# A change to a kernel

A Trainium2 kernel in raw Bass. Each change is traced through the code before it is run; then its result is given, and at the end why.

## The inputs

From the reference program:

~~~python
kernel_name = 'mk_hybrid_d1_jaxref_r8_40dc5c'
~~~

The reference program's inputs, by name, type and shape:

~~~text
L0_attn_a_x: float32 [2, 1024, 128]
L0_attn_a_W: float32 [384, 128]
L0_attn_a_b: float32 [384]
L0_attn_b_norm_w: float32 [128]
L0_attn_b_w_q: float32 [128, 1024]
L0_attn_b_w_k: float32 [128, 1024]
L0_attn_b_w_v: float32 [128, 1024]
L0_attn_b_w_out: float32 [1024, 128]
L0_attn_b_scorer_w: float32 [128, 1]
L0_attn_b_scorer_b: float32 [1]
L0_ffn_weight_q: int8 [128, 128]
L0_ffn_weight_scale: float32 [128]
L0_ffn_bias: float32 [128]
~~~

## The kernel

This version passes the check below. Parts that the changes do not touch are left out, as marked.

~~~python
from contextlib import ExitStack
import concourse.bass as bass
from concourse import mybir
F32 = mybir.dt.float32
BF16 = mybir.dt.bfloat16
I32 = mybir.dt.int32
U32 = mybir.dt.uint32
ALU = mybir.AluOpType
ACT = mybir.ActivationFunctionType
X = mybir.AxisListType.X
P = 128
BATCH, SEQ, DIM = 2, 1024, 128
TILES = SEQ // P
NT = BATCH * TILES
BANK = 512
HEADS_A, HD_A = 16, 8
QUAD = 4
# ... lines 18 to 23 left out
HEADS_B, HD_B = 16, 64
PAIRS = HEADS_B // 2
PICKED = 32
KEYS = P + PICKED
MAX_UNITS = []
# ... lines 29 to 33 left out
for _c in range(SEQ // BANK):
    for _j in range(4 * (_c + 1)):
        _lo = max(BANK * _c, P * _j)
        _w = BANK * (_c + 1) - _lo
        PROB_GROUPS.append((_c, _j, _lo, _w, max(1, min(QUAD, BANK // _w))))
PROB_UNITS = []
for _g, (_c, _j, _lo, _w, _n) in enumerate(PROB_GROUPS):
    PROB_UNITS += [(_g, h, _n) for h in range(0, QUAD, _n)]
NG, NU = len(PROB_GROUPS), len(PROB_UNITS)
DIAG = [_j * P >= BANK * _c for _c, _j, *_ in PROB_GROUPS]
UNITS_OF = [[u for u, x in enumerate(PROB_UNITS) if x[0] == g] for g in range(NG)]
MASKED = [u for u, x in enumerate(PROB_UNITS) if DIAG[x[0]]]
def order_of_step():
    cols = [(PROB_GROUPS[g][3]) * n for g, _, n in PROB_UNITS]
    total, at, items, done = sum(cols), 0, [], []
    for u, c in enumerate(cols):
# ... lines 50 to 52 left out
    for g in range(NG):
        items.append((done[UNITS_OF[g][-1]] + SCORE_LAG + WEIGH_LAG, 1, "weigh", g))
# ... lines 55 to 63 left out
STEP = order_of_step()
PROB_SLOTS = NU // 2
SCORE_BANKS = 3
def last_in_bank(u):
    bank = u % SCORE_BANKS
    if u >= SCORE_BANKS:
        return u - SCORE_BANKS
    return max(v for v in range(2 * NU) if v % SCORE_BANKS == bank) - 2 * NU
# ... lines 72 to 85 left out
def build(nc, x, w, b, norm_w, w_q, w_k, w_v, w_out, scorer_w, scorer_b, ffn_w, ffn_s, ffn_b, out):
# ... lines 87 to 91 left out
    with ExitStack() as whole:
        def keep(name, shape, dt):
            return whole.enter_context(nc.sbuf_tensor(name, shape, dt))
        PS = whole.enter_context(nc.psum_tensor("PS", [P, 8, BANK], F32))
# ... lines 96 to 105 left out
def project_a(nc, PS, xs, ident, identb, causal, xv, w, b, q_dram, k_dram, v_dram):
    with ExitStack() as ctx:
# ... lines 108 to 178 left out
        def _(dve):
# ... lines 180 to 184 left out
            for i in range(BATCH):
                for k in range(2):
                    dve.wait_ge(q_ready, 2 * i + k + 1)
                    dve.tensor_scalar(qk[:, 0, i, BANK * k:BANK * (k + 1)], PS[:, 5, :], bcol[:, 0:1],
# ... lines 189 to 204 left out
        def _(act):
# ... lines 206 to 213 left out
            for i in range(BATCH):
                for k in range(2):
                    act.wait_ge(hT_ready, 2 * i + k + 1)
                    act.activation(hT[:, i, BANK * k:BANK * (k + 1)], PS[:, 1 + 2 * i + k, :], ACT.Copy).then_inc(hT_copied, 1)
            for i in range(BATCH):
                for k in range(2):
                    act.wait_ge(k_ready, 2 * i + k + 1)
                    act.activation(qk[:, 1, i, BANK * k:BANK * (k + 1)], PS[:, 6, :], ACT.Identity,
# ... lines 222 to 229 left out
        def _(pe):
# ... lines 231 to 242 left out
            for i in range(BATCH):
                for k in range(2):
# ... lines 245 to 247 left out
                    pe.matmul(PS[:, 5, :], wT[:, 0], hT[:, i, BANK * k:BANK * (k + 1)], start=True, stop=True).then_inc(q_ready, 1)
                    pe.wait_ge(k_taken, n)
                    pe.matmul(PS[:, 6, :], wT[:, 1], hT[:, i, BANK * k:BANK * (k + 1)], start=True, stop=True).then_inc(k_ready, 1)
                    pe.wait_ge(v_taken, 4 * n)
                    for t in range(4):
                        mm = pe.matmul(PS[:, 7, P * t:P * (t + 1)], hT[:, i, BANK * k + P * t:BANK * k + P * (t + 1)], wT[:, 2],
# ... lines 254 to 270 left out
def attend_a(nc, PS, ident, identb, causal, q_dram, k_dram, v_dram, o_dram):
    with ExitStack() as ctx:
# ... lines 273 to 276 left out
        q1 = sb("q1", [P, 2, QUAD, SEQ], BF16)
        k1 = sb("k1", [P, 2, QUAD, SEQ], BF16)
# ... lines 279 to 281 left out
        probs = sb("probs", [P, PROB_SLOTS, BANK], F32)
        ob = sb("ob", [P, 2, BANK], F32)
# ... lines 284 to 293 left out
        scored, exped, masked, summed = sem("scored"), sem("exped"), sem("masked"), sem("summed")
# ... lines 295 to 313 left out
        def _(sp):
            for n in range(2):
                sp.sem_inc(o_out[n], 16 * START)
                sp.sem_inc(rows_loaded[n], 16 * START)
            sp.wait_ge(ones_made, 2)
            load_stacks(sp, 0, 0, q1, k1, max_loaded[0])
# ... lines 320 to 322 left out
            load_stacks(sp, 0, 1, q1, k1, max_loaded[1])
# ... lines 324 to 329 left out
            def step(i, par, more_max, more_prob):
                q = i * 2 + par
                if more_max:
                    sp.wait_ge(max_scored, q * MAX_SLOTS + MAX_SLOTS)
                    sp.sem_inc(sp_met, 1)
                    load_stacks(sp, i + 1, par, q1, k1, max_loaded[par])
                if more_prob:
                    sp.wait_ge(summed, q * NG + START)
                    sp.sem_inc(sp_met, 1)
                    load_stacks(sp, i + par, 1 - par, q2, k2, prob_loaded[1 - par])
                    load_v(sp, i + par, 1 - par)
                for c in range(2):
                    if c == 1 and more_prob:
                        load_rows(i + par, 1 - par)
                    sp.wait_ge(o_copied, q * 2 + c + 1 + START)
                    sp.sem_inc(sp_met, 1)
                    sp.dma_start(o_dram[par, bass.ds(i, 1), :, BANK * c:BANK * (c + 1)].rearrange("g p n -> p (g n)"),
                                 ob[:, c]).then_inc(o_out[c], 16)
            with sp.Fori(0, GROUPS - 1) as i:
                step(i, 0, True, True)
                step(i, 1, True, True)
            step(GROUPS - 1, 0, False, True)
            step(GROUPS - 1, 1, False, False)
# ... lines 353 to 355 left out
        def _(pool):
            for n, (buf, value) in enumerate(((q1, 0.0), (k1, 0.0), (q2, 0.0), (k2, 1.0))):
# ... lines 358 to 360 left out
            def step(i, par):
                for n, u in enumerate(MASKED):
                    g, h0, nh = PROB_UNITS[u]
                    w = PROB_GROUPS[g][3]
                    s = (NU * par + u) % PROB_SLOTS
                    pool.wait_ge(exped, i * (2 * NU) + NU * par + u + 1 + CREDIT)
                    pool.sem_inc(pool_met, 1)
                    v = probs[:, s, 0:nh * w].rearrange("p (h w) -> p h w", h=nh)[:, :, 0:P]
                    pool.affine_select(out=v, in_=v, compare_op=ALU.is_ge, fill=zero, base=0,
                                       pattern=[[0, nh], [1, P]], channel_multiplier=-1).then_inc(masked, 1)
            with pool.Fori(0, GROUPS - 1) as i:
                step(i, 0)
                step(i, 1)
            step(GROUPS - 1, 0)
            step(GROUPS - 1, 1)
        @block.vector
        def _(dve):
            dve.sem_inc(max_drained, MCREDIT)
            def maxima(i, par):
                q = i * 2 + par
                for k, (t, h0, nh) in enumerate(MAX_UNITS):
                    s = (MAX_SLOTS * par + k) % 2
                    w = P * (t + 1)
                    if w <= BANK:
                        per = min(nh, BANK // w) if t < 2 else 1
                        src = PS[:, 2 * s:2 * s + nh // per, 0:per * w]
                        src = src.rearrange("p b (h w) -> p (b h) w", w=w) if nh // per == 1 or per * w == BANK else src
# ... lines 388 to 390 left out
                    dve.tensor_reduce(neg[:, par, h0:h0 + nh, t], src, X, ALU.max, negate=True).then_inc(max_drained, 1)
# ... lines 392 to 405 left out
                dve.sem_inc(max_drained, 1)
# ... lines 407 to 412 left out
        def _(act):
            act.sem_inc(exped, CREDIT)
            act.sem_inc(o_copied, START)
            def step(i, par):
                q = i * 2 + par
                for u, (g, h0, nh) in enumerate(PROB_UNITS):
                    w = PROB_GROUPS[g][3]
                    at = NU * par + u
                    if at >= PROB_SLOTS:
                        act.wait_ge(summed, i * (2 * NG) + NG * ((at - PROB_SLOTS) // NU) + PROB_UNITS[(at - PROB_SLOTS) % NU][0] + 1 + START)
                    else:
                        act.wait_ge(summed, i * (2 * NG) + START)
                    act.wait_ge(scored, i * (2 * NU) + at + 1)
                    act.activation(probs[:, at % PROB_SLOTS, 0:nh * w], PS[:, 4 + at % SCORE_BANKS, 0:nh * w],
                                   ACT.Exp).then_inc(exped, 1)
                    if u == UNITS_OF[4][3]:
                        copy_out(i, par, 0)
                copy_out(i, par, 1)
# ... lines 431 to 435 left out
            with act.Fori(0, GROUPS - 1) as i:
                step(i, 0)
                step(i, 1)
            step(GROUPS - 1, 0)
            step(GROUPS - 1, 1)
        @block.tensor
        def _(pe):
            pe.sem_inc(summed, START)
            def maximum(i, par, k):
# ... lines 445 to 454 left out
                t, h0, nh = MAX_UNITS[k]
                w = P * (t + 1)
                for n in range(nh):
                    h = h0 + n
                    if w <= BANK:
                        per = BANK // w if t < 2 else 1
                        pieces = [(2 * s + n // per, (n % per) * w, 0, w)]
                    else:
                        pieces = [(2 * s, 0, 0, BANK), (2 * s + 1, 0, BANK, w - BANK)]
                    for bank, at, s0, ws in pieces:
                        last = s0 + ws == w
                        mm = pe.matmul(PS[:, bank, at:at + ws], q1[:, par, h, P * t:P * (t + 1)],
                                       k1[:, par, h, s0:s0 + ws], start=True, stop=not last)
                        if last:
                            mm = pe.matmul(PS[:, bank, at + ws - P:at + ws], identb[:], causal[:], start=False, stop=True)
                mm.then_inc(max_scored, 1)
            def score(i, par, u):
                g, h0, nh = PROB_UNITS[u]
# ... lines 473 to 477 left out
                pe.wait_ge(exped, i * (2 * NU) + last_in_bank(at) + 1 + CREDIT)
                for n in range(nh):
                    mm = pe.matmul(PS[:, 4 + at % SCORE_BANKS, n * w:(n + 1) * w], k2[:, par, h0 + n, P * j:P * (j + 1)],
                                   q2[:, par, h0 + n, lo:lo + w], start=True, stop=True)
                mm.then_inc(scored, 1)
            def weigh(i, par, g):
                q = i * 2 + par
                c, j, lo, w, per = PROB_GROUPS[g]
                last = UNITS_OF[g][-1]
                if DIAG[g]:
                    pe.wait_ge(masked, q * len(MASKED) + MASKED.index(last) + 1)
                else:
                    pe.wait_ge(exped, q * NU + last + 1 + CREDIT)
                if j == 0:
                    pe.wait_ge(o_copied, q * 2 + c + START)
                for h in range(QUAD):
                    u = UNITS_OF[g][h // per]
                    s = (NU * par + u) % PROB_SLOTS
                    mm = pe.matmul(PS[32 * h:32 * (h + 1), 7, lo - BANK * c:BANK], vb[:, par, j, h],
                                   probs[:, s, (h % per) * w:(h % per + 1) * w], start=j == 0, stop=j == 4 * c + 3)
                mm.then_inc(summed, 1)
            def step(i, par, ahead):
                i1, par1 = (i, 1) if par == 0 else (i + 1, 0)
                for what, n in STEP:
                    if what == "score":
                        score(i, par, n)
                    elif what == "weigh":
                        weigh(i, par, n)
                    elif ahead:
                        maximum(i1, par1, n)
            for k in range(MAX_SLOTS):
                maximum(0, 0, k)
            with pe.Fori(0, GROUPS - 1) as i:
                step(i, 0, True)
                step(i, 1, True)
            step(GROUPS - 1, 0, True)
            step(GROUPS - 1, 1, False)
def gather_a(nc, PS, xs, ident, o_dram):
    with ExitStack() as ctx:
# ... lines 517 to 542 left out
        def _(dve):
            for n in range(NT):
                bank = PS[:, n % 8, :].rearrange("p (h d) -> p h d", d=32)
                dve.wait_ge(turned, n + 1)
                dve.reciprocal(inv[:, n], bank[:, :, HD_A]).then_inc(inverted, 1)
                dve.wait_ge(inverted, n + 1)
                dve.tensor_tensor(y[:, n // TILES, n % TILES].rearrange("p (h d) -> p h d", d=HD_A), bank[:, :, 0:HD_A],
# ... lines 550 to 556 left out
def ffn(nc, PS, xs, identb, wq, ws, wb, out):
    with ExitStack() as ctx:
        def sb(name, shape, dt):
            return ctx.enter_context(nc.sbuf_tensor(name + ("_2" if out is not None else "_1"), shape, dt))
        def sem(name):
            return ctx.enter_context(nc.semaphore(name + ("_2" if out is not None else "_1")))
# ... lines 563 to 583 left out
        def _(sp):
            sp.dma_start(w64[:].rearrange("p c w -> p (c w)"), wq.bitcast(I32)).then_inc(w_in, 16)
            sp.dma_start(wsrow[:], over(ws[None], [P, P])).then_inc(w_in, 16)
            sp.dma_start(brow[:], over(wb[None], [P, P])).then_inc(w_in, 16)
            if out is not None:
# ... lines 589 to 654 left out
def attend_b(nc, PS, xs, ident, identb, causal, norm_w, w_q, w_k, w_v, w_out, scorer_w, scorer_b):
    with ExitStack() as ctx:
        def sb(name, shape, dt):
            return ctx.enter_context(nc.sbuf_tensor(name, shape, dt))
        wq = sb("wq", [P, HEADS_B * HD_B], F32)
        wk = sb("wk", [P, HEADS_B * HD_B], F32)
        wv = sb("wv", [P, HEADS_B * HD_B], F32)
# ... lines 662 to 666 left out
        pick_b(nc, PS, xs, ident, causal, norm_w, w_q, w_k, w_v, w_out, scorer_w, scorer_b, wq, wk, wv, wo, hT, masks, kT, vg)
        windows_b(nc, PS, xs, ident, identb, wq, wk, wv, wo, hT, masks, kT, vg)
def pick_b(nc, PS, xs, ident, causal, norm_w, w_q, w_k, w_v, w_out, scorer_w, scorer_b, wq, wk, wv, wo, hT, masks, kT, vg):
    with ExitStack() as ctx:
# ... lines 671 to 681 left out
        scores = sb("scores", [BATCH, SEQ], F32)
        left = sb("left", [BATCH, 2, SEQ], F32)
        top = sb("top", [BATCH, PICKED], F32)
        index = sb("index", [BATCH, PICKED], U32)
# ... lines 686 to 704 left out
        def _(sp):
# ... lines 706 to 710 left out
            for dst, src in ((wk, w_k), (wv, w_v), (wq, w_q)):
# ... lines 712 to 729 left out
        def _(dve):
# ... lines 731 to 742 left out
            chain(dve.tensor_scalar(scores[:], PS[0:BATCH, 4:6, :].rearrange("p b n -> p (b n)"), scb[:, 0:1], None, ALU.add))
            src = scores[:]
            for r in range(PICKED // 8):
                chain(dve.max(top[:, 8 * r:8 * r + 8], src))
                chain(dve.max_index(index[:, 8 * r:8 * r + 8], top[:, 8 * r:8 * r + 8], src))
# ... lines 748 to 750 left out
            dve.tensor_copy(indexf[:], index[:]).then_inc(indexed, 1)
# ... lines 752 to 771 left out
                        "p (g r d) -> p g r d", g=HEADS_B // 4, r=4)[:, :, r]
                    dve.tensor_copy(vg[32 * r:32 * (r + 1), i, :, r, 0:HD_B], src).then_inc(vg_copied, 1)
        @block.scalar
        def _(act):
            for i in range(BATCH):
                layer_norm_act(act, xc[:, i], sq[:, i], st[:, 2, i], i, centred, squared, varied, rooted)
                act.wait_ge(normed, i + 1)
                act.activation(sq[:, i], xn[:, i], ACT.Square).then_inc(squared2, 1)
                act.wait_ge(varied2, i + 1)
                act.activation(st2[:, 2, i], st2[:, 2, i], ACT.Sqrt).then_inc(rooted2, 1)
            act.wait_ge(s_in, 64)
            for i in range(BATCH):
                for k in range(2):
                    act.wait_ge(turned, 2 * i + k + 1)
                    act.activation(hT[:, i, BANK * k:BANK * (k + 1)], PS[:, 2 * i + k, :], ACT.Copy, scale=nw[:, 0:1]).then_inc(copied, 1)
            for i in range(BATCH):
                act.wait_ge(gathered, i + 1)
                act.activation(hg[:, i], over(PS[:, 7, PICKED * i:PICKED * (i + 1)][:, None], [P, 4, PICKED]), ACT.Copy,
                               scale=nw[:, 0:1]).then_inc(hg_copied, 1)
        @block.tensor
        def _(pe):
            for i in range(BATCH):
                pe.wait_ge(rmsed, i + 1)
                for t in range(TILES):
                    mm = pe.transpose(PS[:, 2 * i + t // 4, P * (t % 4):P * (t % 4 + 1)], hn[:, i, t], ident[:])
                    if t % 4 == 3:
                        mm.then_inc(turned, 1)
            pe.wait_ge(copied, 4)
            for k in range(2):
                for i in range(BATCH):
                    mm = pe.matmul(PS[0:BATCH, 4 + k, :], scw[:, i], hT[:, i, BANK * k:BANK * (k + 1)], start=i == 0, stop=i == BATCH - 1)
            mm.then_inc(scored, 1)
            pe.wait_ge(indexed, 1)
            pe.wait_ge(consts, 3)
            for i in range(BATCH):
                mm = pe.matmul(PS[:, 6, PICKED * i:PICKED * (i + 1)], rows[:, i], indexf[:], start=True, stop=True)
            mm.then_inc(spread, 1)
            for i in range(BATCH):
                pe.wait_ge(onehots, i + 1)
                if i:
                    pe.wait_ge(hg_copied, i)
                for t in range(TILES):
                    mm = pe.matmul(PS[:, 7, PICKED * i:PICKED * (i + 1)], hn[:, i, t], onehot[:, i, t], start=t == 0, stop=t == TILES - 1)
                mm.then_inc(gathered, 1)
            pe.wait_ge(hg_copied, BATCH)
            pe.wait_ge(w_in, 64)
            for r in range(PAIRS):
                mm = pe.matmul(PS[:, 0, BATCH * PICKED * r:BATCH * PICKED * (r + 1)], wk[:, P * r:P * (r + 1)], hg[:, :, 0], start=True, stop=True)
            mm.then_inc(kg_ready, 1)
            for i in range(BATCH):
                if i == 1:
                    pe.wait_ge(spread_copied, 1)
                for k in range(2):
                    mm = pe.matmul(PS[:, 2 + 2 * i + k, :], hg[:, i].rearrange("p r g -> p (r g)"), wv[:, BANK * k:BANK * (k + 1)],
                                   start=True, stop=True)
                mm.then_inc(vg_ready, 1)
def windows_b(nc, PS, xs, ident, identb, wq, wk, wv, wo, hT, masks, kT, vg):
    with ExitStack() as ctx:
        def sb(name, shape, dt):
            return ctx.enter_context(nc.sbuf_tensor(name, shape, dt))
        def sem(name):
            return ctx.enter_context(nc.semaphore(name))
        hw = sb("hw", [P, 2, P], F32)
        mw = sb("mw", [P, 2, KEYS], BF16)
        qT = sb("qT", [P, 2, PAIRS, P], F32)
        vw = sb("vw", [P, 2, HEADS_B, HD_B + 1], F32)
        nmax = sb("nmax", [P, 2, HEADS_B], F32)
        pr = sb("pr", [P, 2, HEADS_B, KEYS], F32)
        prg = sb("prg", [P, 2, HEADS_B, PICKED], F32)
        pT = sb("pT", [P, HEADS_B, P], F32)
        pgT = sb("pgT", [P, 4, P], F32)
        inv = sb("binv", [P, 2, HEADS_B], F32)
        o = sb("o", [P, HEADS_B, HD_B], F32)
        oT = sb("boT", [P, PAIRS, P], F32)
        h_in = [sem(f"h_in{i}") for i in range(2)]
        m_in = [sem(f"m_in{i}") for i in range(2)]
        v_ones = sem("v_ones")
        t_ready, t_taken = sem("t_ready"), sem("t_taken")
        s_ready, s_maxed, s_taken, exped = sem("s_ready"), sem("s_maxed"), sem("s_taken"), sem("bexped")
        o_ready, o_inv, o_taken = sem("o_ready"), sem("o_inv"), sem("o_taken")
# ... lines 852 to 869 stand in the diff
                sp.dma_start(hw[:, par], hT[:, par, bass.ds(i * P, P)]).then_inc(h_in[par], 16)
                sp.dma_start(mw[:, par], masks[:, par, bass.ds(i, 1)].rearrange("p o k -> p (o k)")).then_inc(m_in[par], 16)
            load(0, 0)
# ... lines 873 to 879 stand in the diff
                    load(i + 1, par)
            with sp.Fori(0, TILES - 1) as i:
                step(i)
        @block.gpsimd
        def _(pool):
            pool.memset(vw[:, :, :, HD_B:HD_B + 1], 1.0).then_inc(v_ones, 1)
# ... lines 886 to 892 stand in the diff
                per = nh // 2
                full = PS[:, s:s + 2, 0:KEYS * per].rearrange("p b (h k) -> p b h k", h=per)
# ... lines 895 to 902 stand in the diff
                                            ALU.subtract)
                ins.then_inc(s_taken, 1)
            def values(i, par, g):
                n = i * 2 + par
                bank = PS[:, 6 + (NO * par + g) % 2, 0:4 * (HD_B + 1)].rearrange("p (h d) -> p h d", h=4)
# ... lines 908 to 914 stand in the diff
            def output(i, par):
                n = i * 2 + par
# ... lines 917 to 951 stand in the diff
                elif name[0] == "v":
                    ins = act.activation(vw[:, par, 8 * k:8 * k + 8, 0:HD_B], bank.rearrange("p (h d) -> p h d", d=HD_B), ACT.Copy)
                elif name == "pg":
                    act.wait_ge(o_ready, n * NO + OC)
                    ins = act.activation(pgT[:], four, ACT.Copy)
                elif name[0] == "p":
                    ins = act.activation(pT[:, 4 * k:4 * k + 4], four, ACT.Copy)
# ... lines 959 to 1022 stand in the diff
                    for b in range(2):
                        lo = HD_B * b
                        pe.matmul(PS[:, s + b, KEYS * k:KEYS * (k + 1)], qT[lo:lo + HD_B, par, h0 // 2 + k],
                                  kT[lo:lo + HD_B, par, h0 // 2 + k], start=k == 0, stop=False, skip_group_check=True)
                for b in range(2):
                    mm = pe.matmul(PS[:, s + b, 0:KEYS * per], identb[:], over(mw[:, par][:, None], [P, per, KEYS]),
                                   start=False, stop=True, skip_group_check=True)
                mm.then_inc(s_ready, 1)
            def turn_probs(i, par, name):
                bank = item(i, par, name)
                if name == "pg":
                    pe.wait_ge(exped, (i * 2 + par) * 4 + 4)
                for r in range(4):
                    if name == "pg":
                        src = prg[:, par, 4 * r:4 * r + 4].rearrange("p h g -> p (h g)")
                    else:
                        src = pr[:, par, 4 * int(name[1]) + r, 0:P]
                    mm = pe.transpose(bank[:, P * r:P * (r + 1)], src, ident[:])
                mm.then_inc(t_ready, 1)
            def weigh(i, par, g):
                n = i * 2 + par
                bank = PS[:, 6 + (NO * par + g) % 2, 0:4 * (HD_B + 1)]
                pe.wait_ge(o_taken, n * NO + g - 1 + OC)
                pe.wait_ge(t_taken, t_index(i, par, f"p{g}") + 1)
                pe.matmul(bank, pgT[:, g], vg[:, par, g].rearrange("p h d -> p (h d)"), start=True, stop=False, skip_group_check=True)
                for r in range(4):
                    h = 4 * g + r
                    mm = pe.matmul(bank[:, (HD_B + 1) * r:(HD_B + 1) * (r + 1)], pT[:, h], vw[:, par, h], start=False, stop=r == 3,
                                   skip_group_check=True)
                mm.then_inc(o_ready, 1)
            def turn_values(i, par, k):
                n = i * 2 + par
                bank = item(i, par, f"o{k}")
                pe.wait_ge(o_taken, n * NO + 2 * k + 2 + OC)
                for r in range(4):
                    e = 2 * (4 * k + r)
                    mm = pe.transpose(bank[:, P * r:P * (r + 1)], o[:, e:e + 2].rearrange("p h d -> p (h d)"), ident[:])
                mm.then_inc(t_ready, 1)
            def output(i, par):
                n = i * 2 + par
                pe.wait_ge(t_taken, t_index(i, par, "o1") + 1)
                bank = PS[:, 6 + (NO * par + 4) % 2, 0:DIM]
                pe.wait_ge(o_taken, n * NO + 4 - 1 + OC)
# ... lines 1066 to 1101 stand in the diff
def kernel(**inputs):
    import numpy as _np
    import concourse.bacc as _bacc
    from concourse import mybir as _mybir
    from concourse.bass_utils import run_bass_kernel_spmd as _run
    nc = _bacc.Bacc("TRN2", target_bir_lowering=False, num_devices=1)
    arrays, args = {}, []
    for name in _INS:
        a = _np.ascontiguousarray(inputs[name])
        if a.dtype.kind in "iu":
            a = a.astype(_np.int64)
        arrays[f"in_{name}_dram"] = a
        args.append(nc.dram_tensor(f"in_{name}_dram", a.shape, _mybir.dt.from_np(a.dtype), kind="ExternalInput").ap())
    args.append(nc.dram_tensor("out_dram", (BATCH, SEQ, DIM), F32, kind="ExternalOutput").ap())
    build(nc, *args)
    return _run(nc, [arrays], core_ids=[0]).results[0]["out_dram"]
~~~

## The check

Each version is built for the chip and then run in the instruction-level simulator with its race detector on. The run must end, and the outputs must be finite and agree with the reference within bounds. A version can fail by a data race, a semaphore race, a deadlock, NaN or inf, wrong values, a read of memory that it has not written, or a refusal by the build. The simulator fills memory that was never written with NaN and refuses most reads of bytes that still belong to an earlier tile.

## Change 1, to the kernel above

~~~diff
--- before.py
+++ after.py
@@ -852,18 +852,22 @@
         sp_met = sem("bsp_met")
         block = ctx.enter_context(nc.Block())
         UNITS = [(0, 6), (6, 6), (12, 4)]
-        T = {"q0": 0, "q1": 1, "k0": 2, "k1": 3, "v0": 4, "v1": 5, "pg": 6, "p0": 7, "p1": 8, "p2": 9, "p3": 10, "o0": 11, "o1": 12}
-        NTI = len(T)
+        STEP = ["pg", "p0", "s0", "p1", "w0", "s1", "p2", "w1", "p3", "s2", "w2", "w3",
+                "q0", "q1", "o0", "k0", "k1", "o1", "v0", "v1", "out"]
+        PROJECTIONS = ["q0", "q1", "k0", "k1", "v0", "v1"]
+        ITEMS = [name for name in STEP if name[0] in "pqkv" or name in ("o0", "o1")]
+        LAST_ITEMS = [name for name in ITEMS if name not in PROJECTIONS]
+        NTI, T0 = len(ITEMS), 2 * len(PROJECTIONS)
         NO = 5
         OC = 2
-        TC = NTI - 6
-        def t_index(i, par, name, first=False):
-            n = (i * 2 + par) * NTI + T[name] + (TC if first else 0)
-            if T[name] < 6:
-                return n
-            return n + (NTI - 6 if isinstance(i, int) and (i, par) == (TILES - 1, 1) else NTI)
-        def t_bank(par, name, first=False):
-            return 4 + t_index(0, par, name, first) % 2
+        def last(i):
+            return isinstance(i, int) and i == TILES - 1
+        def t_index(i, par, name):
+            if last(i):
+                return T0 + (i * 2) * NTI + par * len(LAST_ITEMS) + LAST_ITEMS.index(name)
+            return T0 + (i * 2 + par) * NTI + ITEMS.index(name)
+        def bank_of(par, name, first):
+            return (t_index(0, par, name) if first is None else first) % 2
         @block.sync
         def _(sp):
             def load(i, par):
@@ -873,7 +877,7 @@
             load(0, 1)
             def step(i):
                 for par in range(2):
-                    sp.wait_ge(t_ready, (i * 2 + par + 1) * NTI)
+                    sp.wait_ge(t_ready, t_index(i, par, "pg") + 1)
                     sp.sem_inc(sp_met, 1)
                     sp.wait_ge(s_ready, (i * 2 + par) * 3 + 3)
                     sp.sem_inc(sp_met, 1)
@@ -886,7 +890,7 @@
         @block.vector
         def _(dve):
             dve.sem_inc(o_taken, OC)
-            def softmax(i, par, u):
+            def softmax(i, par, u, first=False):
                 n = (i * 2 + par) * 3 + u
                 h0, nh = UNITS[u]
                 s = 2 * ((3 * par + u) % 2)
@@ -895,8 +899,8 @@
                 mx = nmax[:, par, h0:h0 + nh].rearrange("p (h b) -> p b h", b=2)
                 dve.wait_ge(s_ready, n + 1)
                 dve.tensor_reduce(mx, full, X, ALU.max).then_inc(s_maxed, 1)
-                if u == 0:
-                    dve.wait_ge(t_ready, (i * 2 + par) * NTI)
+                if u == 0 and not first:
+                    dve.wait_ge(t_ready, T0 + (i * 2 + par - 1) * NTI)
                 dve.wait_ge(s_maxed, n + 1)
                 for b in range(2):
                     ins = dve.tensor_tensor(pr[:, par, h0 + b:h0 + nh:2], full[:, b], over(mx[:, b][:, :, None], [P, per, KEYS]),
@@ -908,7 +912,7 @@
                 dve.wait_ge(o_ready, n * NO + g + 1 + OC)
                 dve.reciprocal(inv[:, par, 4 * g:4 * g + 4], bank[:, :, HD_B]).then_inc(o_inv, 1)
                 if g == 0:
-                    dve.wait_ge(t_ready, n * NTI + NTI)
+                    dve.wait_ge(t_ready, t_index(i, par, "pg"))
                 dve.wait_ge(o_inv, n * 4 + g + 1)
                 dve.tensor_tensor(o[:, 4 * g:4 * g + 4], bank[:, :, 0:HD_B], over(inv[:, par, 4 * g:4 * g + 4, None], [P, 4, HD_B]),
                                   ALU.mult).then_inc(o_taken, 1)
@@ -917,35 +921,35 @@
                 tile = xs[:, par, bass.ds(i, 1)].rearrange("p o c -> p (o c)")
                 dve.wait_ge(o_ready, n * NO + NO + OC)
                 dve.tensor_tensor(tile, tile, PS[:, 6 + (NO * par + 4) % 2, 0:DIM], ALU.add).then_inc(o_taken, 1)
-            def step(i, par, ahead):
+            def step(i, par, ahead=True):
                 i1, par1 = (i, 1) if par == 0 else (i + 1, 0)
-                for g in range(4):
-                    values(i, par, g)
-                if ahead:
-                    softmax(i1, par1, 0)
-                    softmax(i1, par1, 1)
+                for name in ("s0", "w0", "s1", "w1", "s2", "w2", "w3"):
+                    if name[0] == "w":
+                        values(i, par, int(name[1]))
+                    elif ahead:
+                        softmax(i1, par1, int(name[1]))
                 output(i, par)
-                if ahead:
-                    softmax(i1, par1, 2)
             for u in range(3):
-                softmax(0, 0, u)
+                softmax(0, 0, u, first=True)
             with dve.Fori(0, TILES - 1) as i:
-                step(i, 0, True)
-                step(i, 1, True)
-            step(TILES - 1, 0, True)
-            step(TILES - 1, 1, False)
+                step(i, 0)
+                step(i, 1)
+            step(TILES - 1, 0)
+            step(TILES - 1, 1, ahead=False)
         @block.scalar
         def _(act):
-            act.sem_inc(t_taken, TC)
-            def take(i, par, name, first=False):
+            def take(i, par, name, first=None):
                 n = i * 2 + par
-                bank = PS[:, t_bank(par, name, first), :]
+                index = t_index(i, par, name) if first is None else first
+                bank = PS[:, 4 + bank_of(par, name, first), :]
                 four = bank.rearrange("p (r t) -> p r t", r=4)
-                act.wait_ge(t_ready, t_index(i, par, name, first) + 1)
+                act.wait_ge(t_ready, index + 1)
                 k = int(name[-1]) if name != "pg" else 0
+                if name == "q0" and first is None:
+                    act.wait_ge(s_ready, n * 3 + 3)
+                if name == "v0" and first is None:
+                    act.wait_ge(o_ready, n * NO + 4 + OC)
                 if name[0] == "q":
-                    if k == 0:
-                        act.wait_ge(s_ready, n * 3)
                     ins = act.activation(qT[:, par, 4 * k:4 * k + 4], four, ACT.Copy, scale=float(HD_B) ** -0.5)
                 elif name[0] == "k":
                     ins = act.activation(kT[:, par, 4 * k:4 * k + 4, 0:P], four, ACT.Copy)
@@ -959,64 +963,62 @@
                 else:
                     ins = act.activation(oT[:, 4 * k:4 * k + 4], four, ACT.Copy)
                 ins.then_inc(t_taken, 1)
-            def exponential(i, par, u):
-                n = (i * 2 + par) * 3 + u
+            def exponential(i, par, name):
+                u = 2 if name == "eg" else int(name[1])
                 h0, nh = UNITS[u]
-                act.wait_ge(s_taken, n + 1)
-                v = pr[:, par, h0:h0 + nh, 0:P]
-                act.activation(v, v, ACT.Exp).then_inc(exped, 1)
-                if u == 2:
+                act.wait_ge(s_taken, (i * 2 + par) * 3 + u + 1)
+                if name == "eg":
                     act.activation(prg[:, par], pr[:, par, :, P:KEYS], ACT.Exp).then_inc(exped, 1)
-            def step(i, par, ahead):
+                else:
+                    v = pr[:, par, h0:h0 + nh, 0:P]
+                    act.activation(v, v, ACT.Exp).then_inc(exped, 1)
+            ORDER = ["pg", "p0", "p1", "e0", "p2", "p3", "e1", "q0", "e2", "q1", "o0", "k0", "eg", "k1", "o1", "v0", "v1"]
+            def step(i, par, ahead=True):
                 i1, par1 = (i, 1) if par == 0 else (i + 1, 0)
-                if ahead:
-                    for name in ("q0", "q1", "k0", "k1", "v0", "v1"):
-                        take(i1, par1, name)
-                for name in ("pg", "p0", "p1", "p2", "p3"):
-                    take(i, par, name)
-                if ahead:
-                    exponential(i1, par1, 0)
-                    exponential(i1, par1, 1)
-                take(i, par, "o0")
-                take(i, par, "o1")
-                if ahead:
-                    exponential(i1, par1, 2)
-            for name in ("q0", "q1", "k0", "k1", "v0", "v1"):
-                take(0, 0, name, first=True)
-            for u in range(3):
-                exponential(0, 0, u)
+                for name in ORDER:
+                    if name[0] == "e":
+                        if ahead:
+                            exponential(i1, par1, name)
+                    elif name not in PROJECTIONS or not last(i):
+                        take(i, par, name)
+            for k, name in enumerate(PROJECTIONS):
+                take(0, 0, name, first=k)
+            exponential(0, 0, "e0")
+            exponential(0, 0, "e1")
+            for k, name in enumerate(PROJECTIONS):
+                take(0, 1, name, first=len(PROJECTIONS) + k)
+            exponential(0, 0, "e2")
+            exponential(0, 0, "eg")
             with act.Fori(0, TILES - 1) as i:
-                step(i, 0, True)
-                step(i, 1, True)
-            step(TILES - 1, 0, True)
-            step(TILES - 1, 1, False)
+                step(i, 0)
+                step(i, 1)
+            step(TILES - 1, 0)
+            step(TILES - 1, 1, ahead=False)
         @block.tensor
         def _(pe):
-            pe.sem_inc(t_ready, TC)
             pe.sem_inc(o_ready, OC)
-            def item(i, par, name, first=False):
-                pe.wait_ge(t_taken, t_index(i, par, name, first) - 1)
-                return PS[:, t_bank(par, name, first), :]
-            def project(i, par, first=False):
-                pe.wait_ge(h_in[par], (i + 1) * 16)
-                for name, w in (("q", wq), ("k", wk)):
-                    for k in range(2):
-                        bank = item(i, par, f"{name}{k}", first)
-                        for r in range(4):
-                            c = P * (4 * k + r)
-                            mm = pe.matmul(bank[:, P * r:P * (r + 1)], w[:, c:c + P], hw[:, par], start=True, stop=True)
-                        mm.then_inc(t_ready, 1)
-                for k in range(2):
-                    bank = item(i, par, f"v{k}", first)
-                    pe.matmul(bank, hw[:, par], wv[:, BANK * k:BANK * (k + 1)], start=True, stop=True).then_inc(t_ready, 1)
-            def scores(i, par, u, first=False, free=False):
+            def item(i, par, name, first=None):
+                if first is None or first >= 2:
+                    pe.wait_ge(t_taken, (t_index(i, par, name) if first is None else first) - 1)
+                return PS[:, 4 + bank_of(par, name, first), :]
+            def project(i, par, name, first=None):
+                bank, k = item(i, par, name, first), int(name[1])
+                if name[0] == "v":
+                    mm = pe.matmul(bank, hw[:, par], wv[:, BANK * k:BANK * (k + 1)], start=True, stop=True)
+                else:
+                    for r in range(4):
+                        c = P * (4 * k + r)
+                        mm = pe.matmul(bank[:, P * r:P * (r + 1)], (wq if name[0] == "q" else wk)[:, c:c + P], hw[:, par],
+                                       start=True, stop=True)
+                mm.then_inc(t_ready, 1)
+            def scores(i, par, u, first=False):
                 n = (i * 2 + par) * 3 + u
                 h0, nh = UNITS[u]
                 s = 2 * ((3 * par + u) % 2)
                 if u == 0:
-                    pe.wait_ge(t_taken, t_index(i, par, "k1", first) + 1)
+                    pe.wait_ge(t_taken, len(PROJECTIONS) if first else T0 + (i * 2 + par - 1) * NTI)
                     pe.wait_ge(m_in[par], (i + 1) * 16)
-                if not free:
+                if not (first and u < 2):
                     pe.wait_ge(s_taken, n - 1)
                 per = nh // 2
                 for k in range(per):
@@ -1066,36 +1068,39 @@
                 for r in range(PAIRS):
                     mm = pe.matmul(bank, oT[:, r], wo[:, r], start=r == 0, stop=r == PAIRS - 1)
                 mm.then_inc(o_ready, 1)
-            def step(i, par, ahead):
+            def step(i, par, ahead=True):
                 i1, par1 = (i, 1) if par == 0 else (i + 1, 0)
-                if ahead:
-                    project(i1, par1)
-                turn_probs(i, par, "pg")
-                turn_probs(i, par, "p0")
-                turn_probs(i, par, "p1")
-                weigh(i, par, 0)
-                turn_probs(i, par, "p2")
-                weigh(i, par, 1)
-                turn_probs(i, par, "p3")
-                weigh(i, par, 2)
-                weigh(i, par, 3)
-                if ahead:
-                    scores(i1, par1, 0)
-                    scores(i1, par1, 1)
-                turn_values(i, par, 0)
-                turn_values(i, par, 1)
-                output(i, par)
-                if ahead:
-                    scores(i1, par1, 2)
+                for name in STEP:
+                    if name[0] == "s":
+                        if ahead:
+                            scores(i1, par1, int(name[1]))
+                    elif name[0] == "w":
+                        weigh(i, par, int(name[1]))
+                    elif name[0] == "p":
+                        turn_probs(i, par, name)
+                    elif name == "out":
+                        output(i, par)
+                    elif name[0] == "o":
+                        turn_values(i, par, int(name[1]))
+                    elif not last(i):
+                        if name == "q0":
+                            pe.wait_ge(h_in[par], (i + 2) * 16)
+                        project(i, par, name)
             pe.wait_ge(v_ones, 1)
-            project(0, 0, first=True)
-            for u in range(3):
-                scores(0, 0, u, first=True, free=u < 2)
+            pe.wait_ge(h_in[0], 16)
+            for k, name in enumerate(PROJECTIONS):
+                project(0, 0, name, first=k)
+            scores(0, 0, 0, first=True)
+            scores(0, 0, 1, first=True)
+            pe.wait_ge(h_in[1], 16)
+            for k, name in enumerate(PROJECTIONS):
+                project(0, 1, name, first=len(PROJECTIONS) + k)
+            scores(0, 0, 2, first=True)
             with pe.Fori(0, TILES - 1) as i:
-                step(i, 0, True)
-                step(i, 1, True)
-            step(TILES - 1, 0, True)
-            step(TILES - 1, 1, False)
+                step(i, 0)
+                step(i, 1)
+            step(TILES - 1, 0)
+            step(TILES - 1, 1, ahead=False)
 _INS = ["L0_attn_a_x", "L0_attn_a_W", "L0_attn_a_b", "L0_attn_b_norm_w", "L0_attn_b_w_q", "L0_attn_b_w_k", "L0_attn_b_w_v",
         "L0_attn_b_w_out", "L0_attn_b_scorer_w", "L0_attn_b_scorer_b", "L0_ffn_weight_q", "L0_ffn_weight_scale",
         "L0_ffn_bias"]
~~~

### Trace

1. The hunks, in order.
- Constants: `T`/`TC` give way to `STEP`, `ITEMS`, `LAST_ITEMS`, `T0`, a new `t_index` and `bank_of` (PSUM banks 4 and 5).
- SP: its wait on `t_ready` before reloading `hw` and `mw`.
- DVE: the waits on `t_ready` before writing `pr` and `o`, and the interleaving of softmax with values.
- ACT: no credit on `t_taken`; in `take` the wait on `s_ready` becomes `n * 3 + 3` and one on `o_ready` is added at v0; `eg` is split from `e2`; new `ORDER`; two projections in the prologue.
- PE: no credit on `t_ready`; `project` works by item; `scores` and `step` are reordered; the projection for `(i+1, par)` runs in `step(i, par)`.

2. Numbering. `ITEMS` is pg p0 p1 p2 p3 q0 q1 o0 k0 k1 o1 v0 v1, so `NTI` = 13 and `T0` = 12. `LAST_ITEMS` is pg p0 p1 p2 p3 o0 o1, which is 7. With q = 2i+par, ordinary steps start at 12+13q. The prologue emits items 0 to 11, and step (0,0) starts at 12. Step (6,1) ends with v1 at 12+169+12 = 193. Step (7,0) starts at 12+182 = 194 and (7,1) at 201. The last item is 207, with no gap.

3. Does the bank agree with the index in the last tiles, where `bank_of` uses `t_index(0, ...)`? o0 is 5 in the short list and 7 in the long one, both odd. o1 is 6 and 10, both even. The par offset is 7 or 13, both odd. (7,1) pg is 201, odd, and `t_index(0,1,"pg")` = 25, odd. Prologue item 11 is odd and the next, 12, even. Banks alternate throughout, and `pe.wait_ge(t_taken, ... - 1)` means item n starts only after item n-2 was taken. In the prologue the wait is skipped only for items 0 and 1. ACT's `ORDER` without the e entries is the same list as `ITEMS`, so the counts mean the same items on both sides.

4. Projection one step earlier: who still reads `qT[:, par]` and `kT[:, par]`? Readers are `scores(i, par, *)`, issued in step q-1. At q0, ACT does `act.wait_ge(s_ready, n * 3 + 3)`, all three units of tile q. The k items follow on ACT's queue. The scores of step q itself are for the other par. `vw[:, par]` is read by `weigh(i, par, g)`. `act.wait_ge(o_ready, n * NO + 4 + OC)` asks for the four weighs of this step, and the count is 2+5q after q steps, so 2+5q+4 is exactly w3. The constant-one column and kT's picked columns are not touched.

5. Are the new operands complete when `scores` reads them? Tile q is projected in step q-2, whose items end at count 12+13(q-1). The wait is `T0 + (i * 2 + par - 1) * NTI`. For (0,1) this gives 12, both prologue projections; for (1,0), 25, the end of step (0,0); for (7,0), 181; for (7,1), 194. Tile (0,0) uses 6. `v1` is included, so `vw` is ready for weigh too.

6. Loads. `load(i+1, par)` overwrites `hw` of tile i, whose readers were projections in step q-2 or the prologue. SP waits for `t_index(i, par, "pg") + 1`: 13 for (0,0), 26 for (0,1). The earlier projections precede that pg in PE order, and the Trainium skill's TensorE page states that matmuls complete in program order. `mw` is covered by `s_ready` at 3q+3. PE's `(i + 2) * 16` matches: 16 after tile 0, 32 after tile 1. In trip 6 it asks for 128, and SP's last trip loads tile 7. pg is emitted before q0 in the same step, so no circle forms. Each earlier load was waited on by PE before the increments SP waits for, so two loads never share an unfinished semaphore count.

7. `pr`, `prg`, `pT`. DVE writes `pr[:, par]` for tile q in step q-1, after `t_ready >= T0 + (q - 1) * NTI`, the end of step q-2, including p3. Does ACT's `eg` read of the old picked columns also end by then? pg of step q-2 waited for `exped` at 4(q-2)+4, whose fourth increment is `eg`; closed. `prg` of tile q is written by ACT after it took pg and later items of step q-2. `pgT` and `pT` are rewritten after `act.wait_ge(o_ready, n * NO + OC)`, which includes the previous `out`; the same wait protects `oT`.

8. `o` and `values`. `dve.wait_ge(t_ready, t_index(i, par, "pg"))` at g = 0 counts everything through the previous step, hence o0 and o1. For (7,1) it is 201, through o1 of (7,0). PE's `turn_values` waits 2 and 4 values through `2 * k + 2`, and `o_taken` rises in the order w0, w1, w2, w3, out, which DVE's new order preserves.

9. Can the new orders block one another? Take a middle step q.
- PE: pg, p0, then s0. s0 needs all items of step q-1 taken, which ACT did before its pg, and s1 of tile q drained.
- ACT: pg, p0, p1, then e0, which needs DVE's s0. PE has already issued s0. PE's p2 item needs p0 taken, which precedes e0.
- PE w0 needs p0 taken. s1 needs units through 3q+2 drained, which the previous step did. w1 needs p1 taken and the previous out drained.
- PE s2 needs s0 drained; DVE runs it first in the step.
- DVE s1 follows w0; both have been issued by PE without needing e1. w2 needs w0 drained and p2 taken; w3 needs w1 drained and p3 taken, and ACT takes p3 before e1.
- ACT e1 needs DVE s1. PE q0 needs p2 taken, q1 needs p3, o0 needs q0, k0 needs q1, k1 needs o0. ACT's e2 needs DVE s2, after w1, and PE has issued s2. `eg` waits on the same unit.
- o1 needs four values; none depends on a later PE item. v0 needs k1 taken, v1 needs o1, out needs o1 taken and w2 drained, since its wait is `4 - 1`.
No cycle appears.

10. Prologue. PE issues items 0-5, scores 0 and 1, items 6-11, then unit 2. ACT takes 0-5, then e0 and e1 (DVE has units 0 and 1 with no `t_ready` wait, as `first`), then 6-11, then e2 and eg. Unit 2 waits `s_taken >= 1`. PE item 8 needs seven takes, which ACT reaches after e1, fed by units already issued. PE's pg of (0,0) waits `exped >= 4`: e0, e1, e2, eg. Nothing blocks.

11. Tail. Step (7,0) on PE skips projections by `last(i)` and still issues scores for (7,1). ACT skips the same six names and keeps the e entries. Step (7,1) has `ahead=False` on all three engines. `take` is never entered for projections there, so the absence of q0 from `LAST_ITEMS` raises no lookup error.

12. Semaphore ownership and PSUM. `t_taken` is now raised by ACT only and `t_ready` by PE only; the removed credits are matched by absolute indices, and the smallest general wait on either is at least 11. Score banks 0-3 still alternate: tile par 0 uses pairs 0, 2, 0 and par 1 uses 2, 0, 2, guarded by `s_taken >= n - 1`. Banks 6 and 7 keep their old formula. The `nmax` reuse lies six units back and follows through `s_taken`, PE and `s_ready`. No buffer grows and operand shapes are unchanged.

13. Weighing. The riskiest new accesses are ACT's early writes to `qT`, `kT` and `vw` in the same step that still consumes that par. The waits `s_ready, n * 3 + 3` and `o_ready, n * NO + 4 + OC` close them. The shortened numbering of the last two tiles keeps parity and count. No fault was found, so the forecast is a run that ends with the reference values.

Verdict before the run: it passes the check (chance of passing: 93 in 100).

### Result

The version passed the check.

## Why change 1 passed

A near version deadlocked:

~~~text
DeadlockException: Deadlock detected!
simulate(): machine quiescent with 6 timeline(s) still parked — deadlock:
  Core 0: PE waits for SP, SP waits for PE.
  The program has branches, so an instruction said to be still to come may never run.
  Core 0: PE is stuck at I-5419 (FusedRegOps, just before kernel.py:1042): h_in0 (Sem211) is 16 and must be >= 32. SP I-3984 (DMACopy, kernel.py:874) would add 16, but comes 4 instructions after I-3969, where SP is stuck.
[cut]
~~~

From that version to this one:

~~~diff
--- before.py
+++ after.py
@@ -1071,6 +1071,4 @@
             def step(i, par, ahead=True):
                 i1, par1 = (i, 1) if par == 0 else (i + 1, 0)
-                if not last(i):
-                    pe.wait_ge(h_in[par], (i + 2) * 16)
                 for name in STEP:
                     if name[0] == "s":
@@ -1086,4 +1084,6 @@
                         turn_values(i, par, int(name[1]))
                     elif not last(i):
+                        if name == "q0":
+                            pe.wait_ge(h_in[par], (i + 2) * 16)
                         project(i, par, name)
             pe.wait_ge(v_ones, 1)
~~~

The tightest spot is the `hw` handshake. SP reloads `hw[:, par]` only after `t_ready >= t_index(i, par, "pg") + 1`, so PE must have issued `pg` of the same step. PE needs that reload before projecting tile `(i + 1, par)`. With PE's `h_in` wait under `if name == "q0"`, PE completes pg and p0 to p3 first. SP's wait for tile (0, 0) is met at `t_ready` 13, and its `s_ready` wait of 3 was met by the prologue. SP then issues the load, and `h_in0` goes from 16 to 32.

The near version put `pe.wait_ge(h_in[par], (i + 2) * 16)` ahead of the whole `STEP` loop. There `t_ready` is 12 after the prologue and SP asks for 13, while PE asks for 32 before issuing the pg that makes it 13. The message shows that pair: `h_in0` is 16 and must be >= 32, PE waits for SP and SP for PE. The part printed here does not show SP's semaphore, so the `t_ready` half is read from the code; the copy 4 instructions after the point where SP is stuck fits the `t_ready` wait, which two `sem_inc` lines and the `s_ready` wait separate from the load.

The rule comes from the code: a wait must stand after every increment its producer needs first. The new early writes to `qT`, `kT` and `vw` are held by `n * 3 + 3` on `s_ready` and `n * NO + 4 + OC` on `o_ready`.

The trace in hindsight. The forecast was right. Step 6 decided the point the near version exposes: it set SP's 13 and 26 against PE's `(i + 2) * 16` and closed the circle with "pg is emitted before q0 in the same step". Steps 4, 5, 7, 8 and 9 close other risks, and the trace's counts stand on recount: 12+13q, 181 and 194 for the last two score waits, 207 as the last item, 11 as the smallest general wait. Step 13 ranked the early `qT`, `kT` and `vw` writes as riskiest, while the near version broke at the `h_in` wait of step 6. The pass settles step 9's question of a cycle in the simulator. A chip run is not run.

To carry over. When work is moved a step earlier, place its input wait after the increment that the loader needs before it can refill the buffer, and write out both engines' counts at the first trip.
